# A change to a kernel

A Trainium2 kernel in raw Bass. Each change is traced through the code before it is run; then its result is given, and at the end why.

## The inputs

From the reference program:

~~~python
kernel_name = 'mk_seq_postln_d1_jaxref_r8_8e675a'
~~~

The reference program's inputs, by name, type and shape:

~~~text
L0_attn_x: float32 [4, 512, 256]
L0_attn_Wq: float32 [256, 256]
L0_attn_bq: float32 [256]
L0_attn_Wk: float32 [256, 256]
L0_attn_bk: float32 [256]
L0_attn_Wv: float32 [256, 256]
L0_attn_bv: float32 [256]
L0_attn_Wo: float32 [256, 256]
L0_attn_bo: float32 [256]
L0_ffn_w_gate: float32 [256, 8]
L0_ffn_w_gate_up: float32 [8, 256, 256]
L0_ffn_w_down: float32 [8, 128, 256]
L0_ffn_w_sh_gate_up: float32 [256, 1024]
L0_ffn_w_sh_down: float32 [512, 256]
~~~

## The kernel

This version passes the check below. Parts that the changes do not touch are left out, as marked.

~~~python
from contextlib import ExitStack
import numpy as np
import concourse.bass as bass
from concourse import mybir
F32 = mybir.dt.float32
F32R = mybir.dt.float32r
BF16 = mybir.dt.bfloat16
I32 = mybir.dt.int32
U32 = mybir.dt.uint32
ALU = mybir.AluOpType
ACT = mybir.ActivationFunctionType
AX = mybir.AxisListType
P = 128
NB, SEQ, D = 4, 512, 256
KD = D // P
NH, DH = 16, 16
HB = P // DH
NE, TOPK, IM, IS = 8, 2, 128, 512
CS = IS // P
TB = SEQ // P
T = NB * TB
TOK = NB * SEQ
NT = -(-((TOK * TOPK + NE * (P - 1)) // P) // 4) * 4
NSLOT = NT * P
EPS_ATT, EPS_LN = 1e-6, 1e-5
AW = KD * 2 * D + KD * D + KD * D
WKV, WQ, WO = 0, KD * 2 * D, KD * 2 * D + KD * D
SH_GU = 0
SH_DN = SH_GU + KD * 2 * IS
EX = SH_DN + CS * D
EX_W = KD * 2 * IM + D
FW = EX + NE * EX_W
CHUNK = 512
NCH = FW // CHUNK
TAG = 2
DT = D + TAG
FILLS = 5
TAG_LOADS = 4
UNIT = 2
RING = 4
WORDS = NT // RING + 1
WORD_TILES = RING + 2
NTW = (WORDS + 1) * RING
E_BITS = (NE - 1).bit_length()
C_ID, C_BLK = 0, P
C_HEAD = C_BLK + P
C_DEC = C_HEAD + HB
C_EPS = C_DEC + TB
C_IOTA = C_EPS + TB
C_TRI = C_IOTA + NE
C_TILE = C_TRI + P
C_TOK = C_TILE + NTW
C_FILL = C_TOK + T
NC_ = C_FILL + TAG
RSQRT_MAGIC = 0x5F3759DF
def build(nc, xT, x, watt, batt, bq, wffn, wgate, consts, out):
    x_scat = nc.dram_tensor("x_slots", [NSLOT, DT], F32).ap()
    y_scat = nc.dram_tensor("y_pairs", [2 * (TOK + P), D], F32).ap()
    ctx = ExitStack()
    with ctx:
        def sb(name, shape, dt=F32):
            return ctx.enter_context(nc.sbuf_tensor(name, shape, dt))
        def sem(name):
            return ctx.enter_context(nc.semaphore(name))
# ... lines 65 to 70 left out
        wg_sb = sb("wg_sb", [P, KD, NE])
# ... lines 72 to 79 left out
        x1 = sb("x1", [P, T, DT])
# ... lines 81 to 89 left out
        x1_t = sb("x1_t", [P, KD, SEQ])
        x1t_hi = sb("x1t_hi", [P, NB, KD, SEQ], F32R)
        x1t_lo = sb("x1t_lo", [P, NB, KD, SEQ], F32R)
        stat = sb("stat", [P, TB, 6])
        mv = sb("mv", [P, 2, TB, 2])
        nw = sb("nw", [P, 2, 4, TB])
        logit = sb("logit", [P, T, NE])
# ... lines 97 to 104 left out
        w_top = sb("w_top", [P, TOPK, T])
# ... lines 106 to 126 left out
        pair = [k_sb[:, :, :].rearrange("p t d -> p (t d)"),
                v_sb[:, :, :, :].rearrange("p t k n -> p (t k n)")[:, 0:2 * UNIT * D],
                o_sb[:, :, :].rearrange("p t d -> p (t d)"),
                x1_t[:, :, :].rearrange("p k n -> p (k n)"),
                q_t[:, :, :].rearrange("p k n -> p (k n)"),
                stage[:, :, :].rearrange("p a n -> p (a n)")]
        PAIRS = len(pair)
        pair = [o.rearrange("p (i j d) -> p i j d", i=UNIT, j=TOPK) for o in pair]
        ident = cst[:, C_ID:C_ID + P]
        blk = cst[:, C_BLK:C_BLK + P]
        headm = cst[:, C_HEAD:C_HEAD + HB]
        bank = [ctx.enter_context(nc.psum_tensor(f"bank{i}", [P, 512], F32)) for i in range(8)]
        names = """b_cleared cst_in bias_in small_in watt_in0 watt_in1 watt_in2 res_in0 res_in1 res_in2 res_in3
            xt_in0 xt_in1 stage_in0 stage_in1 zero_in
            bf_ready bias_ready ones_ready kvw_split qw_split ow_split wf_split wf_staged_free
            xhi_ready xlo_ready kv_mm kv_out q_mm q_out kvp_mm kvm_out num_mm o_out ot_mm ot_hi_out ot_lo_out
            y_mm r_out x1_out x1t_mm x1f_out x1hi_out x1lo_out lg_mm lg_out
            hot_out rank_mm slots_out exp_in exp_out te_out scattered0 scattered1 scattered2 scattered3
            sgu_mm sg_out sh_out shh_out shl_out sdn_mm sres_out
            xt_e_mm xe_hi_out xe_lo_out egu_mm eg_out eh_out eht_mm he_hi_out he_lo_out ey_mm ey_out
            fill_made tags_out dst_out bn_out acc_out ln_out fin_out stored
            dve_chain pool_chain act_chain tail_norm""".split()
        S = {n: sem(n) for n in names}
        xg_in = [sem(f"xg_in{u}") for u in range(RING)]
        ey_st = [sem(f"ey_st{u}") for u in range(RING)]
        pair_in = [sem(f"pair_in{n}") for n in range(T // UNIT)]
        tag_in = [sem(f"tag_in{n}") for n in range(TAG_LOADS)]
        xt_in = [S["xt_in0"], S["xt_in1"]]
        stage_in = [S["stage_in0"], S["stage_in1"]]
        def rstd(v, link, h):
            va, y, t, m = (nw[:, h, n, :] for n in range(4))
            link(v.tensor_scalar(va, mv[:, h, :, 1], EPS_LN, None, ALU.add))
            link(v.tensor_scalar(y.bitcast(I32), va.bitcast(I32), -0.5, float(RSQRT_MAGIC), ALU.mult, ALU.add))
            for _ in range(3):
                link(v.tensor_tensor(t, y, y, ALU.mult))
                link(v.tensor_tensor(t, t, va, ALU.mult))
                link(v.tensor_scalar(t, t, -0.5, 1.5, ALU.mult, ALU.add))
                link(v.tensor_tensor(y, t, y, ALU.mult))
            link(v.tensor_tensor(m, mv[:, h, :, 0], y, ALU.mult))
            return v.tensor_scalar(m, m, -1.0, None, ALU.mult)
        block = ctx.enter_context(nc.Block())
# ... lines 168 to 230 left out
        def _(pe):
# ... lines 232 to 236 left out
            def proj_kv(b, t):
                i = b * TB + t
                if t == 0:
                    pe.wait_ge(S["xhi_ready"], b + 1)
                    pe.wait_ge(S["xlo_ready"], b + 1)
                if i >= 2:
                    pe.wait_ge(S["kv_out"], i - 1)
                o = bank[t % 2][:, :]
                mm(o, one_f[:, :], b_row[:, 0:2 * D], start=True, stop=False)
                for k in range(KD):
                    c = slice(t * P, (t + 1) * P)
                    w = slice(WKV + k * 2 * D, WKV + (k + 1) * 2 * D)
                    last = split3(o, xt_hi[:, b % 2, k, c], xt_lo[:, b % 2, k, c], wa_hi[:, w], wa_lo[:, w],
                                  False, k == KD - 1)
                last.then_inc(S["kv_mm"], 1)
            def proj_q(b):
                if b == 0:
                    pe.wait_ge(S["qw_split"], 2)
                for m in range(KD):
                    if b >= 1:
                        pe.wait_ge(S["q_out"], KD * (b - 1) + m + 1)
                    if b >= 2:
                        pe.wait_ge(S["x1f_out"], KD * (b - 2) + m + 1)
                    o = bank[2 + m][:, :]
                    for k in range(KD):
                        w = slice(WQ + k * D + m * P, WQ + k * D + (m + 1) * P)
                        last = split3(o, wa_hi[:, w], wa_lo[:, w], xt_hi[:, b % 2, k, :], xt_lo[:, b % 2, k, :],
                                      k == 0, k == KD - 1)
                    last.then_inc(S["q_mm"], 1)
# ... lines 266 to 273 left out
                        last = mm(o, k_sb[:, t, m * P:(m + 1) * P], v_sb[:, t, m, :],
                                  start=(t == 0), stop=(t == TB - 1))
                last.then_inc(S["kvp_mm"], 1)
            def attend(b):
                pe.wait_ge(S["kvm_out"], b + 1)
                pe.wait_ge(S["q_out"], KD * (b + 1))
                for t in range(TB):
                    if t >= 2:
                        pe.wait_ge(S["o_out"], TB * b + t - 1)
                    elif b >= 1:
                        pe.wait_ge(S["r_out"], TB * b)
                    o = bank[5 + t % 2]
                    for m in range(KD):
                        last = mm(o[:, m * (P + HB):(m + 1) * (P + HB)], q_t[:, m, t * P:(t + 1) * P], kvm[:, m, :],
                                  start=True, stop=True)
                    last.then_inc(S["num_mm"], 1)
            def o_transposed(b):
                if b >= 1:
                    pe.wait_ge(S["lg_out"], b)
                    pe.wait_ge(S["ot_lo_out"], KD * b)
                for t in range(TB):
                    pe.wait_ge(S["o_out"], TB * b + t + 1)
                    for m in range(KD):
                        last = nc.tensor.transpose(bank[(4, 7)[m]][:, t * P:(t + 1) * P],
                                                   o_sb[:, t, m * P:(m + 1) * P], ident)
                last.then_inc(S["ot_mm"], 1)
            def proj_o(b):
                pe.wait_ge(S["ot_hi_out"], KD * (b + 1))
                pe.wait_ge(S["ot_lo_out"], KD * (b + 1))
                if b == 0:
                    pe.wait_ge(S["ow_split"], 2)
                for t in range(TB):
                    if t >= 2:
                        pe.wait_ge(S["r_out"], TB * b + t - 1)
                    o = bank[5 + t % 2][:, 0:D]
                    mm(o, one_f[:, :], b_row[:, 2 * D:3 * D], start=True, stop=False)
                    for k in range(KD):
                        c = slice(t * P, (t + 1) * P)
                        w = slice(WO + k * D, WO + (k + 1) * D)
                        last = split3(o, ot_hi[:, k, c], ot_lo[:, k, c], wa_hi[:, w], wa_lo[:, w], False, k == KD - 1)
                    last.then_inc(S["y_mm"], 1)
            def x1_transposed(b):
                pe.wait_ge(S["x1_out"], TB * (b + 1))
                if b < NB - 1:
                    pe.wait_ge(S["q_out"], KD * (b + 2))
                for t in range(TB):
                    for m in range(KD):
                        last = nc.tensor.transpose(bank[2 + m][:, t * P:(t + 1) * P],
                                                   x1[:, b * TB + t, m * P:(m + 1) * P], ident)
                last.then_inc(S["x1t_mm"], 1)
            def router(b):
                pe.wait_ge(S["x1f_out"], KD * (b + 1))
                for t in range(TB):
                    for k in range(KD):
                        last = mm(bank[4][:, t * NE:(t + 1) * NE], x1_t[:, k, t * P:(t + 1) * P], wg_sb[:, k, :],
                                  start=(k == 0), stop=(k == KD - 1))
                last.then_inc(S["lg_mm"], 1)
            def ranks():
                pe.wait_ge(S["hot_out"], 1)
                o = bank[4][:, 0:T * NE]
                mm(o, tri[:, :], hot_m[:, :], start=True, stop=False, skip_group_check=True)
                for s in range(1, T):
                    mm(o[:, s * NE:], ones[:, :], hot_m[:, 0:(T - s) * NE], start=False, stop=(s == T - 1),
                       skip_group_check=True)
                for t in range(T):
                    last = mm(bank[7][:, 0:NE], ones[:, :], hot_m[:, t * NE:(t + 1) * NE],
                              start=(t == 0), stop=(t == T - 1))
                last.then_inc(S["rank_mm"], 1)
            def shared_gu(b, c):
                i = b * CS + c
                if c == 0:
                    pe.wait_ge(S["x1hi_out"], KD * (b + 1))
                    pe.wait_ge(S["x1lo_out"], KD * (b + 1))
                if i >= 2:
                    pe.wait_ge(S["sh_out"], i - 1)
                for g in range(2):
                    o = bank[2 * (i % 2) + g][:, :]
                    for k in range(KD):
                        w = slice(SH_GU + k * 2 * IS + g * IS + c * P, SH_GU + k * 2 * IS + g * IS + (c + 1) * P)
                        last = split3(o, wf_hi[:, w], wf_lo[:, w], x1t_hi[:, b, k, :], x1t_lo[:, b, k, :],
                                      k == 0, k == KD - 1)
                last.then_inc(S["sgu_mm"], 1)
            def shared_dn(b):
                pe.wait_ge(S["shh_out"], CS * (b + 1))
                pe.wait_ge(S["shl_out"], CS * (b + 1))
                for t in range(TB):
                    if b >= 1:
                        pe.wait_ge(S["sres_out"], TB * (b - 1) + 2 * (t // 2) + 2)
                    o = bank[5 + t // 2][:, (t % 2) * D:(t % 2 + 1) * D]
                    for c in range(CS):
                        w = slice(SH_DN + c * D, SH_DN + (c + 1) * D)
                        n = slice(t * P, (t + 1) * P)
                        last = split3(o, hh_hi[:, c, n], hh_lo[:, c, n], wf_hi[:, w], wf_lo[:, w], c == 0, c == CS - 1)
                    if t % 2:
                        last.then_inc(S["sdn_mm"], 1)
            pe.wait_ge(S["ones_ready"], 2)
            pe.wait_ge(S["bias_ready"], 2)
            pe.wait_ge(S["kvw_split"], 2)
            for t in range(TB):
                proj_kv(0, t)
            proj_q(0)
            pe.wait_ge(S["cst_in"], 16)
            pe.wait_ge(S["small_in"], 32)
            for b in range(NB):
                k_t_v(b)
                if b >= 1:
                    x1_transposed(b - 1)
                if b + 1 < NB:
                    proj_kv(b + 1, 0)
                    proj_kv(b + 1, 1)
                attend(b)
                if b >= 1:
                    router(b - 1)
                if b + 1 < NB:
                    proj_kv(b + 1, 2)
                    proj_kv(b + 1, 3)
                o_transposed(b)
                if b + 1 < NB:
                    proj_q(b + 1)
                proj_o(b)
            pe.wait_ge(S["wf_split"], 2 * (EX // CHUNK))
            shared_gu(0, 0)
            x1_transposed(NB - 1)
            pe.wait_ge(S["ot_lo_out"], KD * NB)
            router(NB - 1)
            pe.wait_ge(S["x1f_out"], KD * NB)
            shared_gu(0, 1)
            shared_gu(0, 2)
            pe.wait_ge(S["lg_out"], NB)
            pe.wait_ge(S["bf_ready"], 2)
            ranks()
            shared_gu(0, 3)
            pe.wait_ge(S["r_out"], T)
            shared_gu(1, 0)
            shared_dn(0)
            for c in range(1, CS):
                shared_gu(1, c)
            shared_gu(2, 0)
            shared_dn(1)
            for c in range(1, CS):
                shared_gu(2, c)
            shared_dn(2)
            def e_transposed(j, u, rounds, first=False):
                pe.wait_ge(xg_in[u], 16 * rounds)
                if not first:
# ... lines 419 to 485 left out
        def _(act):
            copy, activation = nc.scalar.copy, nc.scalar.activation
            chain = [0]
            def link(ins):
                chain[0] += 1
                ins.then_inc(S["act_chain"], 1)
                act.wait_ge(S["act_chain"], chain[0])
# ... lines 493 to 498 left out
            def split_x_hi(b):
                act.wait_ge(xt_in[b % 2], 16 * (b // 2 + 1))
                if b >= 2:
                    act.wait_ge(S["q_mm"], KD * (b - 1))
                for k in range(KD):
                    last = copy(xt_hi[:, b % 2, k, :], xt_raw[:, b % 2, k, :])
                last.then_inc(S["xhi_ready"], 1)
            def kv_out(b, t):
                act.wait_ge(S["kv_mm"], b * TB + t + 1)
                if b >= 1 and t == 0:
                    act.wait_ge(S["kvp_mm"], b)
                o = bank[t % 2]
                activation(k_sb[:, t, :], o[:, 0:D], ACT.Relu, scale=cst[:, C_DEC + t:C_DEC + t + 1])
                copy(v_sb[:, t, :, 0:P], o[:, D:2 * D].rearrange("p (k n) -> p k n", k=KD)).then_inc(S["kv_out"], 1)
            def q_out(b):
                for m in range(KD):
                    act.wait_ge(S["q_mm"], KD * b + m + 1)
                    if b >= 1:
                        act.wait_ge(S["num_mm"], TB * b)
                    activation(q_t[:, m, :], bank[2 + m][:, :], ACT.Relu, bias=bq_sb[:, m:m + 1]).then_inc(S["q_out"], 1)
            def ot_hi_out(b):
                act.wait_ge(S["ot_mm"], b + 1)
                if b >= 1:
                    act.wait_ge(S["y_mm"], TB * b)
                for m in range(KD):
                    copy(ot_hi[:, m, :], bank[(4, 7)[m]][:, :]).then_inc(S["ot_hi_out"], 1)
            def x1f_out(b):
                act.wait_ge(S["x1t_mm"], b + 1)
                if b == 0:
                    act.wait_ge(S["zero_in"], 16 * FILLS)
                if b >= 1:
                    act.wait_ge(S["lg_mm"], b)
                    act.wait_ge(S["x1lo_out"], KD * b)
                for m in range(KD):
                    copy(x1_t[:, m, :], bank[2 + m][:, :]).then_inc(S["x1f_out"], 1)
                act.wait_ge(S["x1f_out"], KD * (b + 1))
                for m in range(KD):
                    copy(x1t_hi[:, b, m, :], x1_t[:, m, :]).then_inc(S["x1hi_out"], 1)
            split_x_hi(0)
            act.wait_ge(S["cst_in"], 16)
            for t in range(TB):
                kv_out(0, t)
            split_x_hi(1)
            act.wait_ge(S["small_in"], 32)
            q_out(0)
            for b in range(NB):
                if b >= 1:
                    x1f_out(b - 1)
                if b + 1 < NB:
                    for t in range(TB):
                        kv_out(b + 1, t)
                ot_hi_out(b)
                if b + 1 < NB:
                    q_out(b + 1)
                if b + 2 < NB:
                    split_x_hi(b + 2)
            def shared_sg(b, c):
                i = b * CS + c
                act.wait_ge(S["sgu_mm"], i + 1)
                if i >= 2:
                    act.wait_ge(S["sh_out"], i - 1)
                activation(sg[:, i % 2, :], bank[2 * (i % 2)][:, :], ACT.Silu).then_inc(S["sg_out"], 1)
            def shared_hh(b, c):
                i = b * CS + c
                act.wait_ge(S["sh_out"], i + 1)
                if c == 0 and b >= 1:
                    act.wait_ge(S["sdn_mm"], 2 * b)
                copy(hh_hi[:, c, :], hf[:, i % 2, :]).then_inc(S["shh_out"], 1)
            act.wait_ge(S["q_mm"], KD * NB)
            act.wait_ge(S["xlo_ready"], NB)
            shared_sg(0, 0)
            x1f_out(NB - 1)
            shared_hh(0, 0)
            for c in range(1, 3):
                shared_sg(0, c)
                shared_hh(0, c)
            act.wait_ge(S["tail_norm"], 1)
            activation(wtmp[:, 1, :], wtmp[:, 0, :], ACT.Exp).then_inc(S["exp_out"], 1)
            shared_sg(0, 3)
            shared_hh(0, 3)
            for b in (1, 2):
                for c in range(CS):
                    shared_sg(b, c)
                    shared_hh(b, c)
            def e_x_hi(j, u, first=False):
                act.wait_ge(S["xt_e_mm"], j + 1)
                if not first:
                    act.wait_ge(S["egu_mm"], j - 1)
                copy(xe_hi[:, u % 2, :, :], bank[(4, 7)[u % 2]][:, 0:KD * P].rearrange("p (k n) -> p k n", k=KD)
                     ).then_inc(S["xe_hi_out"], 1)
            def e_silu(j, u, first=False):
                act.wait_ge(S["egu_mm"], j + 1)
                if not first:
# ... lines 592 to 649 left out
        def _(dve):
            v = nc.vector
            chain = [0]
            def link(ins):
                chain[0] += 1
                ins.then_inc(S["dve_chain"], 1)
                dve.wait_ge(S["dve_chain"], chain[0])
            def split_w(sem_in, at, n, hi_only=False):
                raw = wa_raw[:, at:at + n]
                link(v.tensor_copy(wa_hi[:, at:at + n], raw))
# ... lines 660 to 671 left out
            S_ = v.tensor_tensor(b_row[32:33, :], b_raw[32:33, :], b_row[32:33, :].bitcast(F32), ALU.subtract)
# ... lines 673 to 681 left out
            def kvm_out(b):
                dve.wait_ge(S["kvp_mm"], b + 1)
                if b >= 1:
                    dve.wait_ge(S["num_mm"], TB * b)
                for m in range(KD):
                    o = bank[4][:, m * (P + 1):(m + 1) * (P + 1)]
                    v.tensor_tensor(kvm[:, m, 0:P], o[:, 0:P], blk, ALU.mult)
                    last = v.tensor_scalar(kvm[:, m, P:P + HB], headm, o[:, P:P + 1], None, ALU.mult)
                last.then_inc(S["kvm_out"], 1)
            def o_out(b, t):
                dve.wait_ge(S["num_mm"], TB * b + t + 1)
                o = bank[5 + t % 2][:, 0:KD * (P + HB)].rearrange("p (k n) -> p k n", k=KD)
                zt = z[:, t % 2]
                link(v.tensor_scalar(zt, o[:, :, P:P + HB], cst[:, C_EPS + t:C_EPS + t + 1], None, ALU.add))
                link(v.reciprocal(zt, zt))
                if t == 0 and b >= 1:
                    dve.wait_ge(S["ot_mm"], b)
                for m in range(KD):
                    last = v.tensor_tensor(
                        o_sb[:, t, m * P:(m + 1) * P].rearrange("p (h e) -> p h e", h=HB),
                        o[:, m, 0:P].rearrange("p (h e) -> p h e", h=HB),
                        zt[:, m, :].unsqueeze(2).broadcast_to([P, HB, DH]), ALU.mult)
                last.then_inc(S["o_out"], 1)
            def ot_lo_out(b):
                if b >= 1:
                    dve.wait_ge(S["y_mm"], TB * b)
                for m in range(KD):
                    dve.wait_ge(S["ot_hi_out"], KD * b + m + 1)
                    v.tensor_tensor(ot_lo[:, m, :], bank[(4, 7)[m]][:, :], ot_hi[:, m, :].bitcast(F32),
                                    ALU.subtract).then_inc(S["ot_lo_out"], 1)
            def r_out(b, t):
# ... lines 713 to 715 left out
                r = x1[:, b * TB + t, 0:D]
                v.tensor_tensor(r, bank[5 + t % 2][:, 0:D], r, ALU.add).then_inc(S["r_out"], 1)
                dve.wait_ge(S["r_out"], TB * b + t + 1)
                link(v.bn_stats(stat[:, t, :], r))
                return v.bn_aggr(mv[:, 0, t, :], stat[:, t, :])
            def x1_out(b):
                for t in range(TB):
                    last = r_out(b, t)
                link(last)
                link(rstd(v, link, 0))
                for t in range(TB):
                    r = x1[:, b * TB + t, 0:D]
                    v.tensor_scalar(r, r, nw[:, 0, 1, t:t + 1], nw[:, 0, 3, t:t + 1], ALU.mult, ALU.add
                                    ).then_inc(S["x1_out"], 1)
            def top_two(b):
                dve.wait_ge(S["lg_mm"], b + 1)
                ts = slice(b * TB, (b + 1) * TB)
                v.tensor_copy(logit[:, ts, :], bank[4][:, 0:TB * NE].rearrange("p (t e) -> p t e", t=TB)
                              ).then_inc(S["lg_out"], 1)
                dve.wait_ge(S["lg_out"], b + 1)
                for t in range(b * TB, (b + 1) * TB):
                    link(v.max(top_v[:, t, :], logit[:, t, :]))
                    last = v.max_index(top_i[:, t, :], top_v[:, t, :], logit[:, t, :])
                link(last)
            for b in range(NB):
                kvm_out(b)
                for t in range(TB):
                    o_out(b, t)
                if b >= 1:
                    top_two(b - 1)
                ot_lo_out(b)
                x1_out(b)
            def shared_h(b, c):
                i = b * CS + c
                dve.wait_ge(S["sg_out"], i + 1)
                if i >= 2:
                    dve.wait_ge(S["shh_out"], i - 1)
                v.tensor_tensor(hf[:, i % 2, :], bank[2 * (i % 2) + 1][:, :], sg[:, i % 2, :], ALU.mult
                                ).then_inc(S["sh_out"], 1)
            def shared_lo(b, c):
                i = b * CS + c
                dve.wait_ge(S["shh_out"], i + 1)
                v.tensor_tensor(hh_lo[:, c, :], hf[:, i % 2, :], hh_hi[:, c, :].bitcast(F32), ALU.subtract
                                ).then_inc(S["shl_out"], 1)
            def shared_out(b):
                for t in range(TB):
                    if t % 2 == 0:
                        dve.wait_ge(S["sdn_mm"], 2 * b + t // 2 + 1)
                    r = x1[:, b * TB + t, 0:D]
                    if t == 0:
                        dve.wait_ge(S[f"scattered{b}"], 16 * TOPK * TB)
                    v.tensor_tensor(r, bank[5 + t // 2][:, (t % 2) * D:(t % 2 + 1) * D], r, ALU.add
                                    ).then_inc(S["sres_out"], 1)
# ... lines 769 to 778 left out
            def slots():
                c, ct, ci = cnt, cnt_i, None
                dve.wait_ge(S["rank_mm"], 1)
                link(v.tensor_scalar(ct[:, 0, :], bank[7][:, 0:NE], float(P - 1), None, ALU.add))
                link(v.tensor_scalar(ct[:, 1, :], ct[:, 0, :], P.bit_length() - 1, None, ALU.logical_shift_right))
                link(v.tensor_copy(c[:, 0, :], ct[:, 1, :]))
                link(v.memset(c[:, 1, :], 1.0))
                link(v.tensor_tensor_scan(c[:, 2, :], c[:, 1, :], c[:, 0, :], 0.0, ALU.mult, ALU.add))
                link(v.tensor_tensor(c[:, 3, :], c[:, 2, :], c[:, 0, :], ALU.subtract))
                link(v.tensor_scalar(c[:, 4, :], c[:, 3, :], float(P), None, ALU.mult))
                link(v.tensor_tensor(pos[:, :].rearrange("p (t e) -> p t e", t=T),
                                     bank[4][:, 0:T * NE].rearrange("p (t e) -> p t e", t=T),
                                     c[:, 4, :].unsqueeze(1).broadcast_to([P, T, NE]), ALU.add))
                for j in range(TOPK):
                    link(v.tensor_tensor(hot[:, j, :], hot[:, j, :], pos[:, :], ALU.mult))
                    link(v.tensor_reduce(slot_f[:, j, :], hot[:, j, :].rearrange("p (t e) -> p t e", t=T), AX.X, ALU.add))
                v.tensor_copy(slot[:, :, :], slot_f[:, :, :]).then_inc(S["slots_out"], 1)
                link(v.tensor_tensor(te_c[:, :, :], c[:, 2, :].unsqueeze(1).broadcast_to([P, NTW, NE]),
                                     cst[:, C_TILE:C_TILE + NTW].unsqueeze(2).broadcast_to([P, NTW, NE]), ALU.is_le))
                link(v.tensor_reduce(te_f[:, :], te_c[:, :, :], AX.X, ALU.add))
                link(v.tensor_scalar(te_f[:, :], te_f[:, :], float(NE - 1), None, ALU.min))
                def column(n):
                    return te_f[0:1, :].rearrange("p (q w) -> p q w", w=RING)[:, n // RING:n // RING + WORDS, n % RING]
                link(v.tensor_copy(te_w[:, :], column(WORD_TILES - 1)))
                for n in reversed(range(WORD_TILES - 1)):
                    dst = te_w if n else te_i
                    ins = v.scalar_tensor_tensor(dst[:, :], te_w[:, :], float(1 << E_BITS), column(n), ALU.mult, ALU.add)
                    if n:
                        link(ins)
                ins.then_inc(S["te_out"], 1)
                dve.wait_ge(S["exp_out"], 1)
                link(v.tensor_scalar(wtmp[:, 2, :], wtmp[:, 1, :], 1.0, None, ALU.add))
                link(v.reciprocal(w_top[:, 0, :], wtmp[:, 2, :]))
                link(v.tensor_tensor(w_top[:, 1, :], wtmp[:, 1, :], w_top[:, 0, :], ALU.mult))
            dve.wait_ge(S["xhi_ready"], NB)
            dve.wait_ge(S["q_mm"], KD * NB)
            dve.wait_ge(S["xlo_ready"], NB)
            shared_h(0, 0)
            top_two(NB - 1)
            route()
            for c in range(3):
                if c:
                    shared_h(0, c)
                shared_lo(0, c)
            slots()
            shared_h(0, 3)
            shared_lo(0, 3)
            shared_h(1, 0)
            shared_out(0)
            shared_lo(1, 0)
            for c in range(1, CS):
                shared_h(1, c)
                shared_lo(1, c)
            shared_h(2, 0)
            shared_out(1)
            shared_lo(2, 0)
            for c in range(1, CS):
                shared_h(2, c)
                shared_lo(2, c)
            shared_out(2)
            for n in range(TAG_LOADS):
                j = slice(n * NT // TAG_LOADS, (n + 1) * NT // TAG_LOADS)
                dve.wait_ge(tag_in[n], 16)
                link(v.tensor_tensor(dst_f[:, j], tag[:, j, 1], te_f[:, j.start + RING - 1:j.stop + RING - 1], ALU.not_equal))
                v.tensor_tensor(dst[:, j], dst_f[:, j], tag[:, j, 0], ALU.add).then_inc(S["dst_out"], 1)
# ... lines 844 to 877 left out
            e_h(NT - 1, (NT - 1) % RING)
            for s in (NT - 2, NT - 1):
                e_h_lo(s, s % RING)
            def combine(b, t):
                i = b * TB + t
                dve.wait_ge(pair_in[i // UNIT], 16)
                dve.wait_ge(S["sres_out"], i + 1)
                r, y = x1[:, i, 0:D], pair[i // UNIT % PAIRS]
                link(v.scalar_tensor_tensor(r, y[:, i % UNIT, 0, :], w_top[:, 0, i:i + 1], r, ALU.mult, ALU.add))
                v.scalar_tensor_tensor(r, y[:, i % UNIT, 1, :], w_top[:, 1, i:i + 1], r, ALU.mult, ALU.add
                                       ).then_inc(S["acc_out"], 1)
                dve.wait_ge(S["acc_out"], i + 1)
                link(v.bn_stats(stat[:, t, :], r))
                if b >= 2 and t == 0:
                    dve.wait_ge(S["ln_out"], b - 1)
                v.bn_aggr(mv[:, b % 2, t, :], stat[:, t, :]).then_inc(S["bn_out"], 1)
            for c in range(CS):
                shared_h(3, c)
                shared_lo(3, c)
                for t in range(3 * c, 3 * (c + 1)):
                    combine(t // TB, t % TB)
            shared_out(3)
            for t in range(TB):
                combine(3, t)
        @block.gpsimd
        def _(pool):
            g = nc.gpsimd
            g.memset(fill[:, 0:D], 0.0).then_inc(S["pool_chain"], 1)
            pool.wait_ge(S["cst_in"], 16)
            g.tensor_copy(fill[:, D:DT], cst[:, C_FILL:C_FILL + TAG]).then_inc(S["pool_chain"], 1)
            pool.wait_ge(S["pool_chain"], 2)
            pool.sem_inc(S["fill_made"], 1)
            def split_x_lo(b):
                pool.wait_ge(S["xhi_ready"], b + 1)
                for k in range(KD):
                    last = g.tensor_tensor(xt_lo[:, b % 2, k, :], xt_raw[:, b % 2, k, :],
                                           xt_hi[:, b % 2, k, :].bitcast(F32), ALU.subtract)
                last.then_inc(S["xlo_ready"], 1)
# ... lines 916 to 918 left out
                g.tensor_copy(wf_hi[:, c], stage[:, i % 2, :]).then_inc(S["wf_split"], 1)
# ... lines 920 to 922 left out
            def x1_lo(b):
                pool.wait_ge(S["x1hi_out"], KD * (b + 1))
                for m in range(KD):
                    g.tensor_tensor(x1t_lo[:, b, m, :], x1_t[:, m, :], x1t_hi[:, b, m, :].bitcast(F32),
                                    ALU.subtract).then_inc(S["x1lo_out"], 1)
            per = -(-NCH // NB)
            split_x_lo(0)
            split_x_lo(1)
            done = 0
            for b in range(NB):
                if b >= 1:
                    x1_lo(b - 1)
                for _ in range(per):
                    if done < NCH:
                        split_chunk(done)
                        done += 1
                if b + 2 < NB:
                    split_x_lo(b + 2)
            x1_lo(NB - 1)
            pool.wait_ge(S["zero_in"], 16 * FILLS)
# ... lines 943 to 958 left out
            def link(ins):
                chain[0] += 1
                ins.then_inc(S["pool_chain"], 1)
                pool.wait_ge(S["pool_chain"], chain[0])
            for b in range(NB):
                pool.wait_ge(S["bn_out"], TB * (b + 1))
                if b >= 2:
                    pool.wait_ge(S["fin_out"], TB * (b - 1))
                rstd(g, link, b % 2).then_inc(S["ln_out"], 1)
def constants():
    p = np.arange(P)
    c = np.zeros((P, NC_), np.float32)
# ... lines 971 to 984 left out
def kernel(**inputs):
# ... lines 986 to 1004 left out
    aps = [nc.dram_tensor(f"in_{n}", v.shape, mybir.dt.from_np(v.dtype), kind="ExternalInput").ap()
           for n, v in arrays.items()]
    out = nc.dram_tensor("out_0", [NB, SEQ, D], F32, kind="ExternalOutput").ap()
# ... lines 1008 to 1011 left out
~~~

## The check

Each version is built for the chip and then run in the instruction-level simulator with its race detector on. The run must end, and the outputs must be finite and agree with the reference within bounds. A version can fail by a data race, a semaphore race, a deadlock, NaN or inf, wrong values, a read of memory that it has not written, or a refusal by the build. The simulator fills memory that was never written with NaN and refuses most reads of bytes that still belong to an earlier tile.

## Change 1, to the kernel above

~~~diff
--- before.py
+++ after.py
@@ -55,7 +55,7 @@
 RSQRT_MAGIC = 0x5F3759DF
 def build(nc, xT, x, watt, batt, bq, wffn, wgate, consts, out):
     x_scat = nc.dram_tensor("x_slots", [NSLOT, DT], F32).ap()
-    y_scat = nc.dram_tensor("y_pairs", [2 * (TOK + P), D], F32).ap()
+    y_scat = nc.dram_tensor("y_pairs", [2 * TOK, D], F32).ap()
     ctx = ExitStack()
     with ctx:
         def sb(name, shape, dt=F32):
@@ -136,6 +136,9 @@
         blk = cst[:, C_BLK:C_BLK + P]
         headm = cst[:, C_HEAD:C_HEAD + HB]
         bank = [ctx.enter_context(nc.psum_tensor(f"bank{i}", [P, 512], F32)) for i in range(8)]
+        lg_bank = bank[5][:, 512 - TB * NE:512]
+        def x1t_bank(b, m):
+            return bank[(4, 7)[m]] if b == NB - 1 else bank[2 + m]
         names = """b_cleared cst_in bias_in small_in watt_in0 watt_in1 watt_in2 res_in0 res_in1 res_in2 res_in3
             xt_in0 xt_in1 stage_in0 stage_in1 zero_in
             bf_ready bias_ready ones_ready kvw_split qw_split ow_split wf_split wf_staged_free
@@ -144,7 +147,7 @@
             hot_out rank_mm slots_out exp_in exp_out te_out scattered0 scattered1 scattered2 scattered3
             sgu_mm sg_out sh_out shh_out shl_out sdn_mm sres_out
             xt_e_mm xe_hi_out xe_lo_out egu_mm eg_out eh_out eht_mm he_hi_out he_lo_out ey_mm ey_out
-            fill_made tags_out dst_out bn_out acc_out ln_out fin_out stored
+            fill_made tags_out dst_out bn_out mom_out acc_out stat_out ln_out fin_out stored
             dve_chain pool_chain act_chain tail_norm""".split()
         S = {n: sem(n) for n in names}
         xg_in = [sem(f"xg_in{u}") for u in range(RING)]
@@ -153,15 +156,22 @@
         tag_in = [sem(f"tag_in{n}") for n in range(TAG_LOADS)]
         xt_in = [S["xt_in0"], S["xt_in1"]]
         stage_in = [S["stage_in0"], S["stage_in1"]]
-        def rstd(v, link, h):
+        def rstd(v, link, h, fused):
             va, y, t, m = (nw[:, h, n, :] for n in range(4))
             link(v.tensor_scalar(va, mv[:, h, :, 1], EPS_LN, None, ALU.add))
             link(v.tensor_scalar(y.bitcast(I32), va.bitcast(I32), -0.5, float(RSQRT_MAGIC), ALU.mult, ALU.add))
             for _ in range(3):
-                link(v.tensor_tensor(t, y, y, ALU.mult))
-                link(v.tensor_tensor(t, t, va, ALU.mult))
-                link(v.tensor_scalar(t, t, -0.5, 1.5, ALU.mult, ALU.add))
-                link(v.tensor_tensor(y, t, y, ALU.mult))
+                if fused:
+                    link(v.scalar_tensor_tensor(t, y, -0.5, y, ALU.mult, ALU.mult))
+                    link(v.tensor_tensor(t, t, va, ALU.mult))
+                    link(v.scalar_tensor_tensor(y, t, 1.5, y, ALU.add, ALU.mult))
+                else:
+                    link(v.tensor_tensor(t, y, y, ALU.mult))
+                    link(v.tensor_tensor(t, t, va, ALU.mult))
+                    link(v.tensor_scalar(t, t, -0.5, 1.5, ALU.mult, ALU.add))
+                    link(v.tensor_tensor(y, t, y, ALU.mult))
+            if fused:
+                return v.scalar_tensor_tensor(m, mv[:, h, :, 0], -1.0, y, ALU.mult, ALU.mult)
             link(v.tensor_tensor(m, mv[:, h, :, 0], y, ALU.mult))
             return v.tensor_scalar(m, m, -1.0, None, ALU.mult)
         block = ctx.enter_context(nc.Block())
@@ -274,10 +284,10 @@
                         last = mm(o, k_sb[:, t, m * P:(m + 1) * P], v_sb[:, t, m, :],
                                   start=(t == 0), stop=(t == TB - 1))
                 last.then_inc(S["kvp_mm"], 1)
-            def attend(b):
+            def attend(b, ts):
                 pe.wait_ge(S["kvm_out"], b + 1)
                 pe.wait_ge(S["q_out"], KD * (b + 1))
-                for t in range(TB):
+                for t in ts:
                     if t >= 2:
                         pe.wait_ge(S["o_out"], TB * b + t - 1)
                     elif b >= 1:
@@ -289,7 +299,6 @@
                     last.then_inc(S["num_mm"], 1)
             def o_transposed(b):
                 if b >= 1:
-                    pe.wait_ge(S["lg_out"], b)
                     pe.wait_ge(S["ot_lo_out"], KD * b)
                 for t in range(TB):
                     pe.wait_ge(S["o_out"], TB * b + t + 1)
@@ -318,14 +327,16 @@
                     pe.wait_ge(S["q_out"], KD * (b + 2))
                 for t in range(TB):
                     for m in range(KD):
-                        last = nc.tensor.transpose(bank[2 + m][:, t * P:(t + 1) * P],
+                        last = nc.tensor.transpose(x1t_bank(b, m)[:, t * P:(t + 1) * P],
                                                    x1[:, b * TB + t, m * P:(m + 1) * P], ident)
                 last.then_inc(S["x1t_mm"], 1)
             def router(b):
                 pe.wait_ge(S["x1f_out"], KD * (b + 1))
+                if b >= 1:
+                    pe.wait_ge(S["lg_out"], b)
                 for t in range(TB):
                     for k in range(KD):
-                        last = mm(bank[4][:, t * NE:(t + 1) * NE], x1_t[:, k, t * P:(t + 1) * P], wg_sb[:, k, :],
+                        last = mm(lg_bank[:, t * NE:(t + 1) * NE], x1_t[:, k, t * P:(t + 1) * P], wg_sb[:, k, :],
                                   start=(k == 0), stop=(k == KD - 1))
                 last.then_inc(S["lg_mm"], 1)
             def ranks():
@@ -375,44 +386,49 @@
             pe.wait_ge(S["cst_in"], 16)
             pe.wait_ge(S["small_in"], 32)
             for b in range(NB):
+                more = b + 1 < NB
                 k_t_v(b)
+                if more:
+                    proj_kv(b + 1, 0)
+                    proj_kv(b + 1, 1)
+                else:
+                    pe.wait_ge(S["kv_out"], T)
+                    pe.wait_ge(S["wf_split"], 2 * (EX // CHUNK))
+                    shared_gu(0, 0)
+                attend(b, range(0, 2))
+                if more:
+                    proj_kv(b + 1, 2)
+                    proj_kv(b + 1, 3)
                 if b >= 1:
                     x1_transposed(b - 1)
-                if b + 1 < NB:
-                    proj_kv(b + 1, 0)
-                    proj_kv(b + 1, 1)
-                attend(b)
+                attend(b, range(2, TB))
+                if more:
+                    proj_q(b + 1)
+                else:
+                    pe.wait_ge(S["x1f_out"], KD * (NB - 1))
+                    shared_gu(0, 1)
+                o_transposed(b)
                 if b >= 1:
                     router(b - 1)
-                if b + 1 < NB:
-                    proj_kv(b + 1, 2)
-                    proj_kv(b + 1, 3)
-                o_transposed(b)
-                if b + 1 < NB:
-                    proj_q(b + 1)
                 proj_o(b)
-            pe.wait_ge(S["wf_split"], 2 * (EX // CHUNK))
-            shared_gu(0, 0)
+            shared_gu(0, 2)
             x1_transposed(NB - 1)
-            pe.wait_ge(S["ot_lo_out"], KD * NB)
+            shared_gu(0, 3)
             router(NB - 1)
-            pe.wait_ge(S["x1f_out"], KD * NB)
-            shared_gu(0, 1)
-            shared_gu(0, 2)
+            shared_gu(1, 0)
             pe.wait_ge(S["lg_out"], NB)
             pe.wait_ge(S["bf_ready"], 2)
             ranks()
-            shared_gu(0, 3)
+            shared_gu(1, 1)
             pe.wait_ge(S["r_out"], T)
-            shared_gu(1, 0)
             shared_dn(0)
-            for c in range(1, CS):
-                shared_gu(1, c)
-            shared_gu(2, 0)
-            shared_dn(1)
-            for c in range(1, CS):
-                shared_gu(2, c)
-            shared_dn(2)
+            for b in (1, 2):
+                shared_gu(b, 2)
+                shared_gu(b, 3)
+                if b < 2:
+                    shared_gu(b + 1, 0)
+                    shared_gu(b + 1, 1)
+                shared_dn(b)
             def e_transposed(j, u, rounds, first=False):
                 pe.wait_ge(xg_in[u], 16 * rounds)
                 if not first:
@@ -530,28 +546,10 @@
                     act.wait_ge(S["lg_mm"], b)
                     act.wait_ge(S["x1lo_out"], KD * b)
                 for m in range(KD):
-                    copy(x1_t[:, m, :], bank[2 + m][:, :]).then_inc(S["x1f_out"], 1)
+                    copy(x1_t[:, m, :], x1t_bank(b, m)[:, :]).then_inc(S["x1f_out"], 1)
                 act.wait_ge(S["x1f_out"], KD * (b + 1))
                 for m in range(KD):
                     copy(x1t_hi[:, b, m, :], x1_t[:, m, :]).then_inc(S["x1hi_out"], 1)
-            split_x_hi(0)
-            act.wait_ge(S["cst_in"], 16)
-            for t in range(TB):
-                kv_out(0, t)
-            split_x_hi(1)
-            act.wait_ge(S["small_in"], 32)
-            q_out(0)
-            for b in range(NB):
-                if b >= 1:
-                    x1f_out(b - 1)
-                if b + 1 < NB:
-                    for t in range(TB):
-                        kv_out(b + 1, t)
-                ot_hi_out(b)
-                if b + 1 < NB:
-                    q_out(b + 1)
-                if b + 2 < NB:
-                    split_x_hi(b + 2)
             def shared_sg(b, c):
                 i = b * CS + c
                 act.wait_ge(S["sgu_mm"], i + 1)
@@ -564,22 +562,48 @@
                 if c == 0 and b >= 1:
                     act.wait_ge(S["sdn_mm"], 2 * b)
                 copy(hh_hi[:, c, :], hf[:, i % 2, :]).then_inc(S["shh_out"], 1)
+            split_x_hi(0)
+            act.wait_ge(S["cst_in"], 16)
+            for t in range(TB):
+                kv_out(0, t)
+            split_x_hi(1)
+            act.wait_ge(S["small_in"], 32)
+            q_out(0)
+            for b in range(NB - 1):
+                for t in range(TB):
+                    kv_out(b + 1, t)
+                if b >= 1:
+                    x1f_out(b - 1)
+                q_out(b + 1)
+                ot_hi_out(b)
+                if b + 2 < NB:
+                    split_x_hi(b + 2)
             act.wait_ge(S["q_mm"], KD * NB)
             act.wait_ge(S["xlo_ready"], NB)
             shared_sg(0, 0)
+            x1f_out(NB - 2)
+            shared_sg(0, 1)
+            ot_hi_out(NB - 1)
+            shared_hh(0, 0)
+            shared_hh(0, 1)
+            shared_sg(0, 2)
             x1f_out(NB - 1)
-            shared_hh(0, 0)
-            for c in range(1, 3):
-                shared_sg(0, c)
-                shared_hh(0, c)
+            shared_hh(0, 2)
+            shared_sg(0, 3)
+            shared_hh(0, 3)
+            shared_sg(1, 0)
+            shared_sg(1, 1)
             act.wait_ge(S["tail_norm"], 1)
             activation(wtmp[:, 1, :], wtmp[:, 0, :], ACT.Exp).then_inc(S["exp_out"], 1)
-            shared_sg(0, 3)
-            shared_hh(0, 3)
             for b in (1, 2):
-                for c in range(CS):
+                shared_hh(b, 0)
+                shared_hh(b, 1)
+                for c in (2, 3):
                     shared_sg(b, c)
                     shared_hh(b, c)
+                if b < 2:
+                    shared_sg(b + 1, 0)
+                    shared_sg(b + 1, 1)
             def e_x_hi(j, u, first=False):
                 act.wait_ge(S["xt_e_mm"], j + 1)
                 if not first:
@@ -650,9 +674,10 @@
         def _(dve):
             v = nc.vector
             chain = [0]
-            def link(ins):
-                chain[0] += 1
-                ins.then_inc(S["dve_chain"], 1)
+            def link(*instructions):
+                for ins in instructions:
+                    chain[0] += 1
+                    ins.then_inc(S["dve_chain"], 1)
                 dve.wait_ge(S["dve_chain"], chain[0])
             def split_w(sem_in, at, n, hi_only=False):
                 raw = wa_raw[:, at:at + n]
@@ -718,11 +743,13 @@
                 dve.wait_ge(S["r_out"], TB * b + t + 1)
                 link(v.bn_stats(stat[:, t, :], r))
                 return v.bn_aggr(mv[:, 0, t, :], stat[:, t, :])
-            def x1_out(b):
+            def moments(b):
                 for t in range(TB):
                     last = r_out(b, t)
-                link(last)
-                link(rstd(v, link, 0))
+                last.then_inc(S["mom_out"], 1)
+            def x1_out(b):
+                dve.wait_ge(S["mom_out"], b + 1)
+                link(rstd(v, link, 0, fused=True))
                 for t in range(TB):
                     r = x1[:, b * TB + t, 0:D]
                     v.tensor_scalar(r, r, nw[:, 0, 1, t:t + 1], nw[:, 0, 3, t:t + 1], ALU.mult, ALU.add
@@ -730,21 +757,13 @@
             def top_two(b):
                 dve.wait_ge(S["lg_mm"], b + 1)
                 ts = slice(b * TB, (b + 1) * TB)
-                v.tensor_copy(logit[:, ts, :], bank[4][:, 0:TB * NE].rearrange("p (t e) -> p t e", t=TB)
+                v.tensor_copy(logit[:, ts, :], lg_bank.rearrange("p (t e) -> p t e", t=TB)
                               ).then_inc(S["lg_out"], 1)
                 dve.wait_ge(S["lg_out"], b + 1)
                 for t in range(b * TB, (b + 1) * TB):
                     link(v.max(top_v[:, t, :], logit[:, t, :]))
                     last = v.max_index(top_i[:, t, :], top_v[:, t, :], logit[:, t, :])
                 link(last)
-            for b in range(NB):
-                kvm_out(b)
-                for t in range(TB):
-                    o_out(b, t)
-                if b >= 1:
-                    top_two(b - 1)
-                ot_lo_out(b)
-                x1_out(b)
             def shared_h(b, c):
                 i = b * CS + c
                 dve.wait_ge(S["sg_out"], i + 1)
@@ -810,31 +829,52 @@
                 link(v.tensor_scalar(wtmp[:, 2, :], wtmp[:, 1, :], 1.0, None, ALU.add))
                 link(v.reciprocal(w_top[:, 0, :], wtmp[:, 2, :]))
                 link(v.tensor_tensor(w_top[:, 1, :], wtmp[:, 1, :], w_top[:, 0, :], ALU.mult))
+            for b in range(NB - 1):
+                kvm_out(b)
+                for t in range(TB):
+                    o_out(b, t)
+                    if b >= 1 and t == 1:
+                        x1_out(b - 1)
+                ot_lo_out(b)
+                if b >= 1:
+                    top_two(b - 1)
+                moments(b)
+            b = NB - 1
+            kvm_out(b)
+            for t in range(TB):
+                o_out(b, t)
+                if t == 1:
+                    x1_out(b - 1)
             dve.wait_ge(S["xhi_ready"], NB)
             dve.wait_ge(S["q_mm"], KD * NB)
             dve.wait_ge(S["xlo_ready"], NB)
             shared_h(0, 0)
-            top_two(NB - 1)
+            ot_lo_out(b)
+            top_two(b - 1)
+            shared_h(0, 1)
+            moments(b)
+            x1_out(b)
+            shared_lo(0, 0)
+            shared_lo(0, 1)
+            shared_h(0, 2)
+            top_two(b)
             route()
-            for c in range(3):
-                if c:
-                    shared_h(0, c)
-                shared_lo(0, c)
-            slots()
+            shared_lo(0, 2)
             shared_h(0, 3)
             shared_lo(0, 3)
             shared_h(1, 0)
-            shared_out(0)
-            shared_lo(1, 0)
-            for c in range(1, CS):
-                shared_h(1, c)
-                shared_lo(1, c)
-            shared_h(2, 0)
-            shared_out(1)
-            shared_lo(2, 0)
-            for c in range(1, CS):
-                shared_h(2, c)
-                shared_lo(2, c)
+            slots()
+            shared_h(1, 1)
+            for b in (1, 2):
+                shared_lo(b, 0)
+                shared_lo(b, 1)
+                for c in (2, 3):
+                    shared_h(b, c)
+                    shared_lo(b, c)
+                shared_out(b - 1)
+                if b < 2:
+                    shared_h(b + 1, 0)
+                    shared_h(b + 1, 1)
             shared_out(2)
             for n in range(TAG_LOADS):
                 j = slice(n * NT // TAG_LOADS, (n + 1) * NT // TAG_LOADS)
@@ -878,27 +918,40 @@
             e_h(NT - 1, (NT - 1) % RING)
             for s in (NT - 2, NT - 1):
                 e_h_lo(s, s % RING)
-            def combine(b, t):
-                i = b * TB + t
-                dve.wait_ge(pair_in[i // UNIT], 16)
-                dve.wait_ge(S["sres_out"], i + 1)
-                r, y = x1[:, i, 0:D], pair[i // UNIT % PAIRS]
-                link(v.scalar_tensor_tensor(r, y[:, i % UNIT, 0, :], w_top[:, 0, i:i + 1], r, ALU.mult, ALU.add))
-                v.scalar_tensor_tensor(r, y[:, i % UNIT, 1, :], w_top[:, 1, i:i + 1], r, ALU.mult, ALU.add
-                                       ).then_inc(S["acc_out"], 1)
-                dve.wait_ge(S["acc_out"], i + 1)
-                link(v.bn_stats(stat[:, t, :], r))
-                if b >= 2 and t == 0:
+            def combine(n):
+                dve.wait_ge(pair_in[n], 16)
+                tiles = range(n * UNIT, (n + 1) * UNIT)
+                dve.wait_ge(S["sres_out"], tiles[-1] + 1)
+                y = pair[n % PAIRS]
+                link(*(v.scalar_tensor_tensor(x1[:, i, 0:D], y[:, i % UNIT, 0, :], w_top[:, 0, i:i + 1],
+                                              x1[:, i, 0:D], ALU.mult, ALU.add) for i in tiles))
+                for i in tiles:
+                    v.scalar_tensor_tensor(x1[:, i, 0:D], y[:, i % UNIT, 1, :], w_top[:, 1, i:i + 1],
+                                           x1[:, i, 0:D], ALU.mult, ALU.add).then_inc(S["acc_out"], 1)
+                for i in tiles:
+                    dve.wait_ge(S["acc_out"], i + 1)
+                    ins = v.bn_stats(stat[:, i % TB, :], x1[:, i, 0:D])
+                    if i == tiles[-1]:
+                        link(ins)
+                    else:
+                        ins.then_inc(S["stat_out"], 1)
+                dve.wait_ge(S["stat_out"], n + 1)
+                b = tiles[0] // TB
+                if b >= 2:
                     dve.wait_ge(S["ln_out"], b - 1)
-                v.bn_aggr(mv[:, b % 2, t, :], stat[:, t, :]).then_inc(S["bn_out"], 1)
+                for i in tiles:
+                    v.bn_aggr(mv[:, b % 2, i % TB, :], stat[:, i % TB, :]).then_inc(S["bn_out"], 1)
+            units = iter(range(T // UNIT))
             for c in range(CS):
                 shared_h(3, c)
                 shared_lo(3, c)
-                for t in range(3 * c, 3 * (c + 1)):
-                    combine(t // TB, t % TB)
+                if c >= 1:
+                    combine(next(units))
+            for n in range(CS - 1, T // UNIT - UNIT):
+                combine(next(units))
             shared_out(3)
-            for t in range(TB):
-                combine(3, t)
+            for n in units:
+                combine(n)
         @block.gpsimd
         def _(pool):
             g = nc.gpsimd
@@ -930,12 +983,12 @@
             split_x_lo(1)
             done = 0
             for b in range(NB):
-                if b >= 1:
-                    x1_lo(b - 1)
-                for _ in range(per):
+                for n in range(per):
                     if done < NCH:
                         split_chunk(done)
                         done += 1
+                    if n == 1 and b >= 1:
+                        x1_lo(b - 1)
                 if b + 2 < NB:
                     split_x_lo(b + 2)
             x1_lo(NB - 1)
@@ -964,7 +1017,7 @@
                 pool.wait_ge(S["bn_out"], TB * (b + 1))
                 if b >= 2:
                     pool.wait_ge(S["fin_out"], TB * (b - 1))
-                rstd(g, link, b % 2).then_inc(S["ln_out"], 1)
+                rstd(g, link, b % 2, fused=False).then_inc(S["ln_out"], 1)
 def constants():
     p = np.arange(P)
     c = np.zeros((P, NC_), np.float32)
~~~

### Trace

1. Hunks in diff order.
- `y_scat`: 2*(TOK+P) rows become 2*TOK, so 4352 become 4096.
- New names: `lg_bank` is bank 5 columns 480..511, and `x1t_bank` is banks 4 and 7 for b=3, else 2 and 3. New semaphores are `mom_out` and `stat_out`.
- `rstd` gains a fused form for the Vector engine.
- PE: `attend` is split by tile, `router` moves to `lg_bank`, and its `lg_out` wait moves out of `o_transposed`. The shared expert's first matmuls move into batch 3.
- ACT: copies and activations are reordered.
- DVE: `link` takes several instructions, and `moments` is split from `x1_out`. The tail is reordered and `combine` works on units of two tiles.
- Pool: `x1_lo(b-1)` moves after the second chunk, and `rstd` is called with fused=False.

2. Fused `rstd`. The old chain is t=y*y, t*va, -0.5t+1.5, t*y. The new one is t=(y*-0.5)*y, t*va, (t+1.5)*y, which is the same value. The last line gives (mean*-1)*y, equal to the old m. Each step but the returned one is linked, and `x1_out` links that one. The operands are SBUF fp32 on VectorE, and Pool keeps the old form. Closed.

3. PE loop, b=1. `proj_kv(2,0..1)` and `attend(1, 0..1)` come first. `x1_transposed(0)` then waits `x1_out` 4, which DVE gives after `o_out(1,1)`, and that needs only `num_mm` 6. No cycle. It also waits `q_out` 4, so banks 2 and 3 are read out. `proj_q(2)` waits `x1f_out` 1 and 2. ACT runs `kv_out(2,*)`, `x1f_out(0)`, `q_out(2)`, `ot_hi_out(1)`, which matches PE order. `kv_out(2,0)` needs `kvp_mm` 2, given earlier. Closed.

4. b=3. `shared_gu(0,0)` writes banks 0 and 1 after `kv_out` 16. `shared_gu(0,1)` writes banks 2 and 3 after `x1f_out` 6. ACT runs `shared_sg(0,0)`, `x1f_out(2)`, `shared_sg(0,1)`, `ot_hi_out(3)`. DVE runs `shared_h(0,0)`, `ot_lo_out(3)`, `top_two(2)`, `shared_h(0,1)`, `moments(3)`. PE gives `sgu_mm` 2 before `o_transposed(3)`, so nothing waits backwards. `x1_transposed(3)` writes banks 4 and 7 after `proj_o(3)`, which waited both readers (`ot_hi_out` 8, `ot_lo_out` 8). `ranks` follows `router(3)`, which waited `x1f_out` 8. Closed.

5. Is there an alias under `hh_hi`, `hf` or `sg`? `shared_hh(0,0)` now precedes `x1f_out(3)`, which formerly implied that `proj_o(3)` was finished. The allocations are in left-out lines, so this is not judged.

6. Tail waits. `shared_gu(1,0)` is i=4 and waits `sh_out` 3. DVE gives that at `shared_h(0,2)`, before `top_two(3)`. `shared_gu(1,1)` waits `sh_out` 4, from `shared_h(0,3)`, which precedes `slots`. ACT's Exp stands after `shared_sg(1,1)`, whose `sgu_mm` 6 needs `ranks` and `hot_out`, and `route` comes before both. `shared_hh(1,0)` waits `sdn_mm` 2. `shared_dn(0)` needs `shh_out` 4 and `shl_out` 4, both given. `shared_dn(1)` needs `sres_out` 2 and 4, from `shared_out(0)` after `shared_lo(1,3)`. `shared_dn(2)` needs 6 and 8, from `shared_out(1)`. There is no cycle.

7. `combine`. T//UNIT is 8. The c loop takes units 0, 1, 2, range(3,6) takes 3, 4, 5, and 6 and 7 follow `shared_out(3)`. Unit 5 covers tiles 10 and 11 and needs `sres_out` 12, which `shared_out(2)` gave. In each unit the first `bn_stats` raises `stat_out`, waited as n+1, and the second is linked. `bn_out` totals 16. `mv` half reuse for b=2 waits `ln_out` 1. Closed.

8. Pool. NCH is 18 and per is 5, so n==1 is reached in every batch, the last included, and `x1_lo(0..2)` all run. `x1f_out(b)` waits `x1lo_out` KD*b, which is given one iteration earlier. Closed.

9. Bank 5. `attend` uses columns 0..271 and `proj_o` 0..255, while logits sit at 480..511, so the bytes are disjoint. `router(b-1)` comes after `o_transposed(b)`, which waited `o_out` 4(b+1), so the earlier reads are done. Does `top_two(b-1)` read while PE writes the bank? DVE issues `ot_lo_out(b)`, then `top_two(b-1)`. PE's `proj_o(b)` waits `ot_hi_out` and `ot_lo_out` 2(b+1), not `lg_out` b. For b=1, the first bias matmul into bank 5 may run beside DVE's copy of 480..511. The Trainium skill's PSUM page says such pairs on one bank and quadrant collide even at disjoint columns. No printed line orders them, so this stays open as a possible bank conflict. It rests on whether the detector compares banks or bytes. Within the bytes, nothing is lost: a start flag clears bits, not data, and the logit groups are finished.

10. `y_scat`. Which rows are scattered? NT = ceil(40/4)*4 = 40, so there are 5120 slots for 4096 token-expert pairs. The other 1024 slots keep the fill that Pool makes from `cst[:, C_FILL:C_FILL + TAG]`. Destinations are `dst = (tag1 != te_f) + tag0`, covering every slot. A real token gives 2*token plus 0 or 1, that is 0..4095. The old extent 2*(TOK+P) fits a filler tag of 2*(TOK+p) plus 0 or 1: exactly 4096..4351, a dump region of 256 rows.

11. Does anything reroute the fillers? The diff changes neither the fill, nor the `dst` lines, nor `constants`. The filler tags cannot usefully be real rows, because they would overwrite real pairs. They therefore lie at 4096 or above, and the tensor now ends at row 4095. The tag's exact value and any bound in the scatter call are in left-out lines. A bound that silently drops rows would save this, but the old P extra pairs of rows argue that fillers were really written there.

12. Weighing. The dump rows removed in step 10, if no bound drops the fillers, are met by every padding slot on every schedule. The bank 5 overlap of step 9 comes earlier in time, but is only possible and its bytes are disjoint. The waits elsewhere show no cycle, and the counts close. The forecast is an access outside `y_pairs` by the filler rows' scatter. The main alternatives are a pass through a dropping bound, or the bank 5 conflict.

Verdict before the run: it reads memory that it has not written, or goes out of bounds (chance of passing: 33 in 100).

### Result

The version failed with a data race.

~~~text
PsumBankConflict: PSUM bank conflict (core 0): PE WRITE(bank5) and the earlier DVE READ(bank5) both use PSUM bank 5, partitions 0-31, and nothing orders them: the earlier instruction is DVE instruction #94 and engine PE is only synchronized with DVE instructions through #93.
Prior Instruction I-4098 : DVE TensorCopy wait:S[lg_mm]>=1 out=[dt.float32@logit_set:[[128, 128], [1, 32]]] in=[dt.float32@bank5_set+480:[[512, 128], [1, 32]]]  update:S[lg_out]++1
Current Instruction I-477 :  PE Matmult wait:S[ot_lo_out]>=4 out=[dt.float32@bank5_set:[[512, 128], [1, 256]]] in=[dt.float32r@b_row_set+512:[[768, 33], [1, 256]], dt.float32r@one_f_set:[[128, 33], [1, 128]]] start_tensor_calc=True stop_tensor_calc=False tile_size=(64, 128) tile_position=(0, 0) 
~~~

## Why change 1 failed

Another version passed the same check. Against the failing version (the hunks that bear on the fault; 3 others are left out):

~~~diff
--- before.py
+++ after.py
@@ -136,9 +136,9 @@
         blk = cst[:, C_BLK:C_BLK + P]
         headm = cst[:, C_HEAD:C_HEAD + HB]
         bank = [ctx.enter_context(nc.psum_tensor(f"bank{i}", [P, 512], F32)) for i in range(8)]
-        lg_bank = bank[5][:, 512 - TB * NE:512]
+        lg_bank = bank[7][:, 0:TB * NE]
         def x1t_bank(b, m):
-            return bank[(4, 7)[m]] if b == NB - 1 else bank[2 + m]
+            return bank[(4, 6)[m]] if b == NB - 1 else bank[2 + m]
         names = """b_cleared cst_in bias_in small_in watt_in0 watt_in1 watt_in2 res_in0 res_in1 res_in2 res_in3
             xt_in0 xt_in1 stage_in0 stage_in1 zero_in
             bf_ready bias_ready ones_ready kvw_split qw_split ow_split wf_split wf_staged_free
@@ -300,6 +300,8 @@
             def o_transposed(b):
                 if b >= 1:
                     pe.wait_ge(S["ot_lo_out"], KD * b)
+                if b >= 2:
+                    pe.wait_ge(S["lg_out"], b - 1)
                 for t in range(TB):
                     pe.wait_ge(S["o_out"], TB * b + t + 1)
                     for m in range(KD):
@@ -332,6 +334,7 @@
                 last.then_inc(S["x1t_mm"], 1)
             def router(b):
                 pe.wait_ge(S["x1f_out"], KD * (b + 1))
+                pe.wait_ge(S["ot_lo_out"], KD * min(b + 2, NB))
                 if b >= 1:
                     pe.wait_ge(S["lg_out"], b)
                 for t in range(TB):
@@ -403,14 +406,16 @@
                     x1_transposed(b - 1)
                 attend(b, range(2, TB))
                 if more:
-                    proj_q(b + 1)
+                    proj_q(b + 1, [0])
                 else:
                     pe.wait_ge(S["x1f_out"], KD * (NB - 1))
                     shared_gu(0, 1)
                 o_transposed(b)
+                if more:
+                    proj_q(b + 1, [1])
+                proj_o(b)
                 if b >= 1:
                     router(b - 1)
-                proj_o(b)
             shared_gu(0, 2)
             x1_transposed(NB - 1)
             shared_gu(0, 3)
@@ -835,9 +841,9 @@
                     o_out(b, t)
                     if b >= 1 and t == 1:
                         x1_out(b - 1)
+                if b >= 2:
+                    top_two(b - 2)
                 ot_lo_out(b)
-                if b >= 1:
-                    top_two(b - 1)
                 moments(b)
             b = NB - 1
             kvm_out(b)
@@ -848,12 +854,13 @@
             dve.wait_ge(S["xhi_ready"], NB)
             dve.wait_ge(S["q_mm"], KD * NB)
             dve.wait_ge(S["xlo_ready"], NB)
+            top_two(b - 2)
             shared_h(0, 0)
             ot_lo_out(b)
-            top_two(b - 1)
             shared_h(0, 1)
             moments(b)
             x1_out(b)
+            top_two(b - 1)
             shared_lo(0, 0)
             shared_lo(0, 1)
             shared_h(0, 2)
~~~

The rule is the checker's: a PE write and a DVE read of one PSUM bank in the same partitions need an order, whatever columns they use. The PSUM skill page agrees, by bank and quadrant.

The change puts the logits in `bank[5][:, 512 - TB * NE:512]`, columns 480..511. At b=1 PE issues `router(0)`, which raises `lg_mm` to 1, then `proj_o(1)`, whose first bias matmul writes bank 5 columns 0..255. It waits only `ot_hi_out` 4 and `ot_lo_out` 4. DVE runs `ot_lo_out(1)` before `top_two(0)`, so `ot_lo_out` 4 covers DVE only through the subtraction (likely #93). The logit copy, #94, comes after it.

The old `pe.wait_ge(S["lg_out"], b)` in `o_transposed` guarded bank 4. Moved into `router`, it covers only the previous copy.

The repair cures this. Logits move to bank 7, and `router` follows `proj_o` and waits until `ot_lo_out` shows bank 7 read. `top_two(b - 2)` precedes `ot_lo_out(b)`, and `o_transposed` waits `lg_out` b-1 before rewriting bank 7. The last transposes use banks 4 and 6 instead of 4 and 7.

A chip would be harmed when the accesses overlap, which is likely since both the copy and PE's bias matmul stand behind `router(0)` and `ot_lo_out(1)` and can start close together: `PSUM_COLLISION` and mostly wrong data for the reader. Not run on a chip.

The trace in hindsight. Step 9 reached the exact pair, waits and batch, then left it open on "whether the detector compares banks or bytes". The message reports a bank conflict on disjoint columns, so the detector compares banks, and the page that step cited also decides by bank and quadrant. Its "nothing is lost" is also false, since that page reports wrong data for colliding readers at disjoint columns.

Step 12 then called this "only possible" and set it aside because its bytes are disjoint. The missing order is fixed by the code: `ot_lo_out(b)` precedes `top_two(b-1)` on DVE, and `proj_o` has no `lg_out` wait.

Steps 10 and 11 assumed that filler rows land at 4096 or above and are really written, though the tag values and the scatter's bound were not visible. No printed hunk of the passing version restores the old extent, but three hunks are left out, and how the fillers are handled is not printed. The run stopped on the bank conflict, so it does not bear the forecast out.

Step 10's "ceil(40/4)" is off: 5112 // 128 is 39, which still gives NT = 40.

To carry over. When a change moves a small PSUM result into unused columns of a bank that another stage writes, check that the next matmul into that bank waits on the read of the moved result. Disjoint columns do not help, and a semaphore raised by an earlier instruction of the reading engine does not cover it.
